# A change to a kernel

A Trainium2 kernel in Tile for eight cores. Each change is traced through the code before it is run; then its result is given, and at the end why.

## The inputs

From the reference program:

~~~python
kernel_name = 'mk_macaron_d1_jaxref_r2_50e679'
~~~

The reference program's inputs, by name, type and shape, before any split over the cores:

~~~text
L0_attn_x: bfloat16 [4, 4096, 512]
L0_attn_qkv_w: bfloat16 [1536, 512]
L0_attn_qkv_b: bfloat16 [1536]
L0_attn_rpb: bfloat16 [16, 25]
L0_attn_proj_w: bfloat16 [512, 512]
L0_attn_proj_b: bfloat16 [512]
L0_ffn_weight: bfloat16 [512, 512]
L0_ffn_bias: bfloat16 [512]
~~~

## The kernel

This version passes the check below.

~~~python
import concourse.bass as bass
from concourse import mybir
from concourse.libnrt import PhysicalAddress, get_dma_mask_from_physical, logical_to_physical_core_id
from concourse.masks import make_identity
A = mybir.AluOpType
F32 = mybir.dt.float32
BF = mybir.dt.bfloat16
I16 = mybir.dt.int16
ET = mybir.EngineType
ACT = mybir.ActivationFunctionType
AX = mybir.AxisListType.X
NTOK = 16384
OWN = 2048
HALO = 6
LOC = OWN + 2 * HALO
QH = 52
QP = 2 * QH
NB = 10
KPAD = 2092
QPAD = NB * 2 * QP
SCALE = 32 ** -0.5
EPS = 1e-5
def input_shard_spec():
    return {}
def kernel(tc, ins, outs):
    nc = tc.nc
    xin = ins["L0_attn_x"].rearrange("b l d -> (b l) d")
    wqkv, bqkv = ins["L0_attn_qkv_w"], ins["L0_attn_qkv_b"]
    rpb, wp, bp = ins["L0_attn_rpb"], ins["L0_attn_proj_w"], ins["L0_attn_proj_b"]
    wf, bf = ins["L0_ffn_weight"], ins["L0_ffn_bias"]
    out = outs[0].rearrange("b l d -> (b l) d")
    pid = nc.partition_id()
    import contextlib
    with contextlib.ExitStack() as es:
        ec = es.enter_context
        const = ec(tc.sbuf_pool(name="const", bufs=1))
        big = ec(tc.sbuf_pool(name="big", bufs=1))
        wk = ec(tc.sbuf_pool(name="wk", bufs=2))
        sm = ec(tc.sbuf_pool(name="sm", bufs=4))
        cp = ec(tc.sbuf_pool(name="cp", bufs=2))
        xld = ec(tc.sbuf_pool(name="xld", bufs=4))
        pmm = ec(tc.psum_pool(name="pmm", bufs=2))
        ptr = ec(tc.psum_pool(name="ptr", bufs=2))
        psS = ec(tc.psum_pool(name="psS", bufs=2))
        pso = ec(tc.psum_pool(name="pso", bufs=2))
        def perm_view(ap):
            return ap.rearrange("p (b j) -> p j b", b=16)
        def jb(ap):
            return ap.rearrange("p (j b) -> p j b", b=16)
        gath = nc.dram_tensor("gath", [7, 8, 256, 512], BF)
        wfn = cp.tile([128, 4, 512], BF, name="wn")
        for rt in range(4):
            nc.sync.dma_start(out=wfn[:, rt, :], in_=wf[:, :].rearrange("(b j) i -> j b i", j=32)[8 * rt:8 * rt + 8])
        xcur = {}
        def load_x(g):
            t = xld.tile([128, 2, 512], BF, name="xs")
            nc.sync.dma_start(out=t[:], in_=xin[bass.ds(pid * OWN + 256 * g, 256), :].rearrange("(t p) d -> p t d", p=128))
            xcur[g] = t
        load_x(0)
        xh = big.tile([12, 512], BF, name="xh")
        nc.sync.dma_start(out=xh[0:6, :], in_=xin[bass.ds((pid + 7) % 8 * OWN + (OWN - 6), 6), :])
        nc.sync.dma_start(out=xh[6:12, :], in_=xin[bass.ds((pid + 1) % 8 * OWN, 6), :])
        load_x(1)
        wqn = {}
        def load_wq(c):
            t = cp.tile([128, 4, 512], BF, name="wn")
            nc.scalar.dma_start(out=t[:], in_=wqkv[512 * c:512 * c + 512, :].rearrange("(t p) d -> p t d", p=128))
            wqn[c] = t
        load_wq(0)
        bq = const.tile([128, 12], BF, name="bq")
        nc.scalar.dma_start(out=bq[:], in_=bqkv[:].rearrange("(t p) -> p t", p=128))
        rp = const.tile([16, 25], BF, name="rp")
        nc.scalar.dma_start(out=rp[:], in_=rpb[:, :])
        brow = const.tile([128, 2, 512], BF, name="brow")
        nc.scalar.dma_start(out=brow[:, 0, :], in_=bf[:].unsqueeze(0).broadcast_to([128, 512]))
        nc.scalar.dma_start(out=brow[:, 1, :], in_=bp[:].unsqueeze(0).broadcast_to([128, 512]))
        ident = const.tile([128, 128], BF, name="ident")
        make_identity(nc, ident[:])
        mhalf = const.tile([128, 1], F32, name="mhalf")
        nc.vector.memset(mhalf[:], -0.5)
        bqf = const.tile([128, 12], F32, name="bqf")
        nc.vector.tensor_copy(bqf[:], bq[:])
        hb = const.tile([128, 512], BF, name="hb")
        nc.gpsimd.tensor_scalar(jb(hb[:]), perm_view(brow[:, 0, :]), 0.5, None, A.mult)
        xnT = big.tile([128, 4, KPAD], BF, name="xnT")
        QT = big.tile([128, 4, QPAD], BF, name="QT")
        KT = big.tile([128, 4, KPAD], BF, name="KT")
        aT = QT
        x1 = big.tile([128, 16, 512], BF, name="x1")
        x1h = big.tile([128, 512], BF, name="x1h")
        nc.gpsimd.memset(xnT[:, :, LOC:KPAD], 0.0)
        nc.gpsimd.memset(QT[:, :, OWN:QPAD], 0.0)
        nc.gpsimd.memset(KT[:, :, LOC:KPAD], 0.0)
        NV = 3
        vbuf = []
        for i in range(NV):
            vb = big.tile([128, 16, 33], BF, name=f"vb{i}")
            nc.gpsimd.memset(vb[:, :, 32:33], 1.0)
            vbuf.append(vb)
        NE = 6
        ebuf = []
        en = [0]
        for i in range(NE):
            eb = big.tile([128, 428], BF, name=f"eb{i}")
            nc.gpsimd.memset(eb[:, 416:428], 1.0)
            ebuf.append(eb)
        N = 128
        scr = [nc.dram_tensor(f"scr{k}", [16, 64, N], BF) for k in range(2)]
        er = const.tile([16, 2, N], BF, name="er")
        nc.vector.memset(er[:], 0.0)
        exr = const.tile([16, 25], BF, name="exr")
        nc.scalar.activation(exr[:], rp[:], ACT.Exp)
        rev = const.tile([16, 25], BF, name="rev")
        for idx in range(25):
            nc.gpsimd.tensor_copy(rev[:, 24 - idx:25 - idx], exr[:, idx:idx + 1])
        nc.gpsimd.tensor_copy(er[:, 0, 0:1], rev[:, 18:19])
        nc.gpsimd.tensor_copy(er[:, 0, N - 12:N], rev[:, 6:18])
        nc.gpsimd.tensor_copy(er[:, 1, 0:7], rev[:, 18:25])
        nc.gpsimd.tensor_copy(er[:, 1, N - 18:N], rev[:, 0:18])
        for k in range(2):
            nc.scalar.dma_start(out=scr[k][:, :, :], in_=er[:, k, :].unsqueeze(1).broadcast_to([16, 64, N]))
        tmid = big.tile([128, 4, 4, QH], BF, name="tmid")
        tfull = big.tile([128, 4, 4, 6], BF, name="tfull")
        tfirst = big.tile([128, 4, 4, QH], BF, name="tfirst")
        tlast = big.tile([128, 4, 4, QH], BF, name="tlast")
        def toep(s, i0, n, j):
            flat = s[:, :, :].rearrange("h a n -> h (a n)")
            v = flat[:, 0:64 * (N - 1)].rearrange("h (p m) -> p h m", m=N - 1)
            return v[:, :, i0:i0 + n].rearrange("p (r j) m -> p r j m", j=4)[:, :, j, :]
        for j in range(4):
            for half in range(2):
                nc.sync.dma_start(out=tmid[64 * half:64 * half + 64, j, :, :], in_=toep(scr[0], 0, QH, j))
                nc.sync.dma_start(out=tfull[64 * half:64 * half + 64, j, :, :], in_=toep(scr[1], 14 * half, 6, j))
        pm = const.tile([128, 1], F32, name="pm")
        nc.gpsimd.memset(pm[:], 1.0)
        def keep(p0, lo, hi):
            nc.gpsimd.affine_select(out=pm[p0:p0 + 64, :], in_=pm[p0:p0 + 64, :], pattern=[[0, 1]], compare_op=A.is_ge,
                                    fill=0.0, base=-lo, channel_multiplier=1)
            nc.gpsimd.affine_select(out=pm[p0:p0 + 64, :], in_=pm[p0:p0 + 64, :], pattern=[[0, 1]], compare_op=A.is_ge,
                                    fill=0.0, base=hi, channel_multiplier=-1)
        keep(0, 6, 18)
        keep(64, 13, 25)
        var = big.tile([128, 2, 16, 6], BF, name="var")
        nc.vector.tensor_scalar(var[:, 0, :, :], tfull[:].rearrange("p j r i -> p (j r) i"), pm[:, 0:1], None, A.mult)
        for half, i0 in ((0, 0), (1, 14)):
            nc.vector.tensor_copy(var[64 * half:64 * half + 64, 1, :, :],
                                  tmid[64 * half:64 * half + 64].rearrange("p j r i -> p (j r) i")[:, :, i0:i0 + 6])
        sel = big.tile([128, 16, 6], BF, name="sel")
        nc.sync.dma_start(out=sel[0:64, :, :], in_=var[0:64, bass.ds(pid % 2, 1), :, :].rearrange("p o c i -> p (o c) i"))
        nc.sync.dma_start(out=sel[64:128, :, :], in_=var[64:128, bass.ds((pid + 1) % 2, 1), :, :].rearrange("p o c i -> p (o c) i"))
        nc.gpsimd.tensor_copy(tfirst[:], tmid[:])
        nc.gpsimd.tensor_copy(tlast[:], tmid[:])
        nc.gpsimd.tensor_copy(tfirst[0:64].rearrange("p j r i -> p (j r) i")[:, :, 0:6], sel[0:64, :, :])
        nc.gpsimd.tensor_copy(tlast[64:128].rearrange("p j r i -> p (j r) i")[:, :, 14:20], sel[64:128, :, :])
        def quant(st, y, P, G, rstd=None, post=1.0):
            ab = wk.tile([128, 2, 512], BF, name=f"ab{st}")
            yv = y[0:P, 0:G, :]
            nc.vector.tensor_scalar(ab[0:P, 0:G, :].bitcast(I16), yv.bitcast(I16), 0x7fff, None, A.bitwise_and)
            yield
            t = wk.tile([128, 2, 256], BF, name=f"tree{st}")
            nc.vector.tensor_tensor(t[0:P, 0:G, :], ab[0:P, 0:G, 0:256], ab[0:P, 0:G, 256:512], A.max)
            n = 128
            while n >= 16:
                nc.vector.tensor_tensor(t[0:P, 0:G, 0:n], t[0:P, 0:G, 0:n], t[0:P, 0:G, n:2 * n], A.max)
                n //= 2
            yield
            am = t[0:P, 0:G, 0:16]
            a = sm.tile([128, 2, 16], F32, name="a")
            av = a[0:P, 0:G, :]
            nc.vector.tensor_scalar(av, am, 1.0 / 7.5, 1e-30, A.mult, A.max)
            rf = sm.tile([128, 2, 16], F32, name="rf")
            nc.vector.reciprocal(rf[0:P, 0:G, :], av)
            d = sm.tile([128, 2, 16], BF, name="d")
            nc.vector.tensor_copy(d[0:P, 0:G, :], rf[0:P, 0:G, :])
            sb = sm.tile([128, 2, 16], BF, name="sb")
            sbv = sb[0:P, 0:G, :]
            yield
            v = wk.tile([128, 2, 512], BF, name=f"v{st}")
            for g in range(G):
                nc.gpsimd.tensor_tensor(jb(v[0:P, g, :]), jb(y[0:P, g, :]),
                                        d[0:P, g, :].unsqueeze(1).broadcast_to([P, 32, 16]), A.mult)
            yield
            if rstd is not None:
                s = sm.tile([128, 2, 16], F32, name="s")
                nc.gpsimd.tensor_tensor(s[0:P, 0:G, :], am, rstd[0:P, 0:G].unsqueeze(2).broadcast_to([P, G, 16]), A.mult)
                nc.gpsimd.tensor_scalar(sbv, s[0:P, 0:G, :], 1e-30, None, A.max)
            else:
                nc.gpsimd.tensor_scalar(sbv, av, post, None, A.mult)
            vv = v[0:P, 0:G, :]
            Mv = ab[0:P, 0:G, :]
            nc.vector.tensor_scalar(Mv.bitcast(I16), vv.bitcast(I16), 0x7f80, 0x40, A.bitwise_and, A.bitwise_or)
            nc.vector.tensor_scalar(Mv, Mv, 1.5, 16.0, A.max, A.mult)
            yield
            nc.vector.tensor_tensor(vv, vv, Mv, A.add)
            nc.vector.tensor_tensor(vv, vv, Mv, A.subtract)
            yield
            xd = v
            for g in range(G):
                nc.vector.tensor_tensor(jb(xd[0:P, g, :]), jb(v[0:P, g, :]),
                                        sb[0:P, g, :].unsqueeze(1).broadcast_to([P, 32, 16]), A.mult)
            yield
            return xd
        def run(*gens):
            live = [g for g in gens if g is not None]
            while live:
                for g in list(live):
                    try:
                        next(g)
                    except StopIteration:
                        live.remove(g)
        wfT = const.tile([128, 4, 512], BF, name="wfT")
        wqT = const.tile([128, 4, 1536], BF, name="wqT")
        wpT = const.tile([128, 4, 512], BF, name="wpT")
        def prep_wf(g):
            y = wk.tile([128, 2, 512], BF, name="y0")
            for u in range(2):
                nc.scalar.copy(jb(y[:, u, :]), perm_view(wfn[:, 2 * g + u, :]))
            yield
            wd = yield from quant(0, y, 128, 2, None, post=0.5)
            for u in range(2):
                ps = ptr.tile([128, 4, 128], BF, name="tr")
                for k in range(4):
                    nc.tensor.transpose(ps[:, k, :], wd[:, u, 128 * k:128 * k + 128], ident[:])
                nc.scalar.copy(wfT[:, :, 128 * (2 * g + u):128 * (2 * g + u) + 128], ps[:])
                yield
        def prep_wq(c):
            if c:
                load_wq(c)
            for rt in range(4 * c, 4 * c + 4):
                src = wk.tile([128, 512], BF, name="wpm")
                (nc.gpsimd.tensor_copy if rt % 2 else nc.vector.tensor_copy)(jb(src[:]), perm_view(wqn[c][:, rt % 4, :]))
                ps = ptr.tile([128, 4, 128], BF, name="tr")
                for k in range(4):
                    nc.tensor.transpose(ps[:, k, :], src[:, 128 * k:128 * k + 128], ident[:])
                nc.scalar.copy(wqT[:, :, 128 * rt:128 * rt + 128], ps[:])
                yield
        bpe = const.tile([128, 512], BF, name="bpe")
        def prep_wp():
            wpn = cp.tile([128, 4, 512], BF, name="wn")
            for rt in range(4):
                nc.scalar.dma_start(out=wpn[:, rt, :], in_=wp[:, :].rearrange("(b j) i -> j b i", j=32)[8 * rt:8 * rt + 8])
            for rt in range(4):
                ps = ptr.tile([128, 4, 128], BF, name="tr")
                for k in range(4):
                    nc.tensor.transpose(ps[:, k, :], wpn[:, rt, 128 * k:128 * k + 128], ident[:])
                nc.scalar.copy(wpT[:, :, 128 * rt:128 * rt + 128], ps[:])
                yield
            bvb = wk.tile([128, 4, 128], BF, name="bvb")
            nc.gpsimd.tensor_copy(bvb[:], bq[:, 8:12].unsqueeze(2).broadcast_to([128, 4, 128]))
            ps = pmm.tile([128, 512], F32, name="mm")
            for k in range(4):
                nc.tensor.matmul(ps[:], lhsT=bvb[:, k, :], rhs=wpT[:, k, :], start=(k == 0), stop=(k == 3))
            nc.vector.tensor_tensor(jb(bpe[:]), jb(ps[:]), perm_view(brow[:, 1, :]), A.add)
            yield
        def rstd_from(vals, P, G, scale, eps):
            ve = sm.tile([128, 2], F32, name="ve")
            nc.gpsimd.tensor_scalar(ve[0:P, 0:G], vals, scale, eps, A.mult, A.add)
            rs = sm.tile([128, 2], F32, name="rs")
            nc.gpsimd.tensor_tensor(rs[0:P, 0:G], ve[0:P, 0:G], mhalf[0:P, 0:1].broadcast_to([P, G]), A.pow)
            return rs
        Q2 = 7.5 * 7.5
        def ffn_mm(st, xd, P, G):
            ps = ptr.tile([128, 4, 2, 128], BF, name="tr")
            for g in range(G):
                for k in range(4):
                    nc.tensor.transpose(ps[:, k, g, 0:P], xd[0:P, g, 128 * k:128 * k + 128], ident[0:P, 0:P])
            xT = wk.tile([128, 4, 2, 128], BF, name=f"xT{st}")
            nc.scalar.copy(xT[:, :, 0:G, 0:P], ps[:, :, 0:G, 0:P])
            yield
            for g in range(G):
                po = pmm.tile([128, 512], F32, name="mm")
                for k in range(4):
                    nc.tensor.matmul(po[0:P, :], lhsT=xT[:, k, g, 0:P], rhs=wfT[:, k, :], start=(k == 0), stop=(k == 3))
                yield g, po
        res = {}
        def A1(g):
            halo = g < 0
            P, G = (12, 1) if halo else (128, 2)
            def src(u):
                return xh[:, :] if halo else xcur[g][:, u, :]
            mv = sm.tile([128, 2, 2], F32, name="mv")
            y = wk.tile([128, 2, 512], BF, name="y0")
            nm = sm.tile([128, 2], F32, name="nm")
            for u in range(G):
                st = sm.tile([128, 6], F32, name="st")
                nc.vector.bn_stats(st[0:P, :], src(u))
                nc.vector.bn_aggr(mv[0:P, u, :], st[0:P, :])
            nc.vector.tensor_scalar(nm[0:P, 0:G], mv[0:P, 0:G, 0], -1.0, None, A.mult)
            yield
            for u in range(G):
                nc.scalar.activation(jb(y[0:P, u, :]), perm_view(src(u)), ACT.Identity, bias=nm[0:P, u:u + 1])
            rs = rstd_from(mv[0:P, 0:G, 1], P, G, Q2, Q2 * EPS)
            yield
            xd = yield from quant(0, y, P, G, rs)
            xb = wk.tile([128, 2, 512], BF, name="xb")
            for u in range(G):
                nc.gpsimd.tensor_tensor(jb(xb[0:P, u, :]), perm_view(src(u)), jb(hb[0:P, :]), A.add)
            res["A", g] = (xd, xb)
        def A2(g):
            halo = g < 0
            P, G = (12, 1) if halo else (128, 2)
            xd, xb = res.pop(("A", g))
            sums = sm.tile([128, 2], F32, name="sums")
            ssq = sm.tile([128, 2], F32, name="ssq")
            nm2 = sm.tile([128, 2], F32, name="nm2")
            dsts = [x1h[0:P, :]] if halo else [x1[:, 2 * g + u, :] for u in range(G)]
            for it in ffn_mm(0, xd, P, G):
                if it is None:
                    yield
                    continue
                u, po = it
                nc.vector.scalar_tensor_tensor(dsts[u], po[0:P, :], 1.0, xb[0:P, u, :], A.mult, A.add, accum_out=sums[0:P, u:u + 1])
                yield
            nc.vector.tensor_scalar(nm2[0:P, 0:G], sums[0:P, 0:G], -1.0 / 512, None, A.mult)
            for u in range(G):
                jk = wk.tile([128, 512], BF, name="jk")
                nc.scalar.activation(jk[0:P, :], dsts[u], ACT.Square, bias=nm2[0:P, u:u + 1], accum_out=ssq[0:P, u:u + 1])
            yield
            rs2 = rstd_from(ssq[0:P, 0:G], P, G, 1.0 / 512, EPS)
            yield
            xn = wk.tile([128, 2, 512], BF, name="xn")
            for u in range(G):
                nc.vector.tensor_scalar(xn[0:P, u, :], dsts[u], nm2[0:P, u:u + 1], rs2[0:P, u:u + 1], A.add, A.mult)
            yield
            ps = ptr.tile([128, 4, 2, 128], BF, name="tr")
            for u in range(G):
                for k in range(4):
                    nc.tensor.transpose(ps[:, k, u, 0:P], xn[0:P, u, 128 * k:128 * k + 128], ident[0:P, 0:P])
            if halo:
                nc.scalar.copy(xnT[:, :, 0:6], ps[:, :, 0, 0:6])
                nc.scalar.copy(xnT[:, :, OWN + 6:OWN + 12], ps[:, :, 0, 6:12])
            else:
                c = 6 + 256 * g
                nc.scalar.copy(xnT[:, :, c:c + 256], ps[:].rearrange("p k u t -> p k (u t)"))
                for u in range(G):
                    nc.gpsimd.tensor_tensor(dsts[u], dsts[u], bpe[:], A.add)
            yield
        def B(g):
            c0, n = 6 + 256 * g, 256
            for r2 in range(2):
                ps = pmm.tile([128, 2, 256], F32, name="mm")
                for rr in range(2):
                    r = 2 * r2 + rr
                    for k in range(4):
                        nc.tensor.matmul(ps[:, rr, :], lhsT=wqT[:, k, 128 * r:128 * r + 128], rhs=xnT[:, k, c0:c0 + n],
                                         start=(k == 0), stop=(k == 3))
                for rr in range(2):
                    r = 2 * r2 + rr
                    nc.scalar.activation(QT[:, r, c0 - 6:c0 - 6 + n], ps[:, rr, :], ACT.Identity, bias=bqf[:, r:r + 1])
                yield
                ps = pmm.tile([128, 2, 256], F32, name="mm")
                for rr in range(2):
                    r = 4 + 2 * r2 + rr
                    for k in range(4):
                        nc.tensor.matmul(ps[:, rr, :], lhsT=wqT[:, k, 128 * r:128 * r + 128], rhs=xnT[:, k, c0:c0 + n],
                                         start=(k == 0), stop=(k == 3))
                nc.scalar.copy(KT[:, 2 * r2:2 * r2 + 2, c0:c0 + n], ps[:])
                yield
        def Bhalo():
            ps = pmm.tile([128, 4, 2, 6], F32, name="mm")
            for r in range(4):
                for e, c0 in enumerate((0, OWN + 6)):
                    for k in range(4):
                        nc.tensor.matmul(ps[:, r, e, :], lhsT=wqT[:, k, 512 + 128 * r:512 + 128 * r + 128],
                                         rhs=xnT[:, k, c0:c0 + 6], start=(k == 0), stop=(k == 3))
            for e, c0 in enumerate((0, OWN + 6)):
                nc.scalar.copy(KT[:, :, c0:c0 + 6], ps[:, :, e, :])
            yield
        def C(b):
            Es = []
            vbs = []
            for pr in range(2):
                q0 = QP * (2 * b + pr)
                vb = vbuf[(2 * b + pr) % NV]
                ps = pmm.tile([128, 512], F32, name="mm")
                for k in range(4):
                    for half in range(2):
                        s0 = q0 + QH * half
                        nc.tensor.matmul(ps[64 * half:64 * half + 64, :], lhsT=xnT[:, k, s0:s0 + 64],
                                         rhs=wqT[:, k, 1024:1536], start=(k == 0), stop=(k == 3))
                nc.scalar.copy(vb[:, :, 0:32], ps[:].rearrange("p (h d) -> p h d", h=16))
                vbs.append(vb)
                yield
            for jp in range(2):
                sp = [psS.tile([128, 2, 4, QH], F32, name="S") for _ in range(2)]
                for pr in range(2):
                    for r in range(4):
                        for half in range(2):
                            s0 = QP * (2 * b + pr) + QH * half
                            for jj in range(2):
                                j = 2 * jp + jj
                                nc.tensor.matmul(sp[jj][64 * half:64 * half + 64, pr, r, :],
                                                 lhsT=KT[32 * j:32 * j + 32, r, s0:s0 + 64],
                                                 rhs=QT[32 * j:32 * j + 32, r, s0:s0 + QH], start=True, stop=True)
                yield
                for jj in range(2):
                    j = 2 * jp + jj
                    Ef = ebuf[en[0] % NE]
                    en[0] += 1
                    E = Ef[:, 0:416].rearrange("p (a r q) -> p a r q", a=2, r=4)
                    nc.scalar.activation(E, sp[jj][:], ACT.Exp, scale=SCALE)
                    if b in (0, NB - 1):
                        for pr in range(2):
                            tab = tfirst if (b == 0 and pr == 0) else (tlast if (b == NB - 1 and pr == 1) else tmid)
                            nc.vector.tensor_tensor(E[:, pr], E[:, pr], tab[:, j], A.mult)
                    else:
                        nc.vector.tensor_tensor(E, E, tmid[:, j].unsqueeze(1).broadcast_to([128, 2, 4, QH]), A.mult)
                    Es.append(Ef)
                    yield
            for pr in range(2):
                q0 = QP * (2 * b + pr)
                at = wk.tile([128, 16, 32], BF, name="at")
                for hf in range(2):
                    po = pso.tile([128, 8, 33], F32, name="po")
                    for hh in range(8):
                        h = 8 * hf + hh
                        j, r = h % 4, h // 4
                        for half in range(2):
                            e0 = QH * (4 * pr + r)
                            nc.tensor.matmul(po[64 * half:64 * half + 64, hh, :], lhsT=Es[j][64 * half:64 * half + 64, e0:e0 + 64],
                                             rhs=vbs[pr][64 * half:64 * half + 64, h, :], start=True, stop=True)
                    rc = sm.tile([128, 8], F32, name="rc")
                    nc.vector.reciprocal(rc[:], po[:, :, 32])
                    nc.vector.tensor_tensor(at[:, 8 * hf:8 * hf + 8, :], po[:, :, 0:32],
                                            rc[:].unsqueeze(2).broadcast_to([128, 8, 32]), A.mult)
                    yield
                ps2 = ptr.tile([128, 4, 128], BF, name="tr")
                for k in range(4):
                    nc.tensor.transpose(ps2[:, k, :], at[:, 4 * k:4 * k + 4, :].rearrange("p h d -> p (h d)"), ident[:])
                for half in range(2):
                    nc.scalar.copy(aT[:, :, q0 + QH * half:q0 + QH * half + QH], ps2[:, :, 64 * half:64 * half + QH])
                yield
        def D1(t2):
            G = 2
            sums = sm.tile([128, 2], F32, name="sums")
            ssq = sm.tile([128, 2], F32, name="ssq")
            nm2 = sm.tile([128, 2], F32, name="nm2")
            x2 = wk.tile([128, 2, 512], BF, name="x2")
            y = wk.tile([128, 2, 512], BF, name="y1")
            for g in range(G):
                t = 2 * t2 + g
                ps = pmm.tile([128, 512], F32, name="mm")
                for k in range(4):
                    nc.tensor.matmul(ps[:], lhsT=aT[:, k, 128 * t:128 * t + 128], rhs=wpT[:, k, :], start=(k == 0), stop=(k == 3))
                nc.vector.scalar_tensor_tensor(x2[:, g, :], ps[:], 1.0, x1[:, t, :], A.mult, A.add, accum_out=sums[:, g:g + 1])
                yield
            nc.vector.tensor_scalar(nm2[:, 0:G], sums[:, 0:G], -1.0 / 512, None, A.mult)
            for g in range(G):
                nc.vector.tensor_scalar(y[:, g, :], x2[:, g, :], nm2[:, g:g + 1], None, A.add)
                jk = wk.tile([128, 512], BF, name="jk")
                nc.scalar.activation(jk[:], x2[:, g, :], ACT.Square, bias=nm2[:, g:g + 1], accum_out=ssq[:, g:g + 1])
            yield
            rs = rstd_from(ssq[:, 0:G], 128, G, Q2 / 512, Q2 * EPS)
            xd = yield from quant(1, y, 128, G, rs)
            for g in range(G):
                nc.gpsimd.tensor_tensor(x2[:, g, :], x2[:, g, :], hb[:], A.add)
            res["D", t2] = (xd, x2)
        def D2(t2):
            xd, x2 = res.pop(("D", t2))
            mine = cp.tile([128, 2, 512], BF, name="mine")
            for it in ffn_mm(1, xd, 128, 2):
                if it is None:
                    yield
                    continue
                g, po = it
                nc.vector.tensor_tensor(mine[:, g, :].rearrange("p (b j) -> p j b", b=16), jb(po[:]), jb(x2[:, g, :]), A.add)
                yield
            to_rank0(t2, mine)
            yield
        def to_rank0(c, mine):
            for arm in tc.SwitchCoreId([ET.Pool, ET.SP]):
                rank, base = arm.logical % 8, arm.logical - arm.logical % 8
                pas = [PhysicalAddress.from_phys(logical_to_physical_core_id(base + r, arm.node_id_4), node_id=arm.node_id_4)
                       for r in range(8)]
                masks = [get_dma_mask_from_physical(p.phys, pas[0].phys) for p in pas]
                if rank:
                    cc.remote_dma(gath[rank - 1, c].rearrange("(t p) d -> p t d", p=128), mine[:], remote_sem=cc.sems[c],
                                  pid=pas[0].pnc, routing_id=pas[0].rid, dma_engine_mask=masks[rank])
                else:
                    if c == 0:
                        cc.wait_entry_barrier(synchronizes=[gath[:, :, :, :]])
                    nc.sync.dma_start(out=out[256 * c:256 * c + 256, :].rearrange("(t p) d -> p t d", p=128), in_=mine[:])
                    cc.wait_inc(cc.sems[c], sum(m.bit_count() for m in masks[1:]), acquire=[gath[:, :, :, :]])
                    for r in range(7):
                        nc.sync.dma_start(out=out[OWN * (r + 1) + 256 * c:OWN * (r + 1) + 256 * c + 256, :], in_=gath[r, c])
        def chain(*gens):
            for g in gens:
                yield from g
        run(prep_wf(0))
        run(prep_wf(1), prep_wq(0))
        run(A1(-1), prep_wq(1))
        run(A1(0), prep_wq(2))
        run(A2(-1))
        run(prep_wp())
        bwin = {0: [0], 1: [1], 2: [2], 3: [3], 4: [4, 5], 5: [6], 6: [7], 7: [8, 9]}
        cc = ec(tc.collective(replica_groups=[list(range(8))], shared_outs=[gath[:, :, :, :]], sems=8))
        for s in range(1, 13):
            if s + 1 < 8:
                load_x(s + 1)
            gens = []
            if 0 <= s - 6 < 8:
                gens.append(D2(s - 6))
            if 0 <= s - 5 < 8:
                gens.append(D1(s - 5))
            if 0 <= s - 3 < 8:
                gens.append(chain(*[C(b) for b in bwin[s - 3]]))
            if s == 2:
                run(Bhalo())
            if 0 <= s - 2 < 8:
                gens.append(B(s - 2))
            if 0 <= s - 1 < 8:
                gens.append(A2(s - 1))
            if s < 8:
                gens.append(A1(s))
            run(*gens)
        run(D2(7))
~~~

## The check

Each version is built for the chip and then run in the instruction-level simulator with its race detector on. The run must end, and the outputs must be finite and agree with the reference within bounds. A version can fail by a data race, a semaphore race, a deadlock, NaN or inf, wrong values, a read of memory that it has not written, or a refusal by the build. The simulator fills memory that was never written with NaN and refuses most reads of bytes that still belong to an earlier tile. Tile gives a tile its slot at its first write; tiles of one tag take their slots in the order in which the code first writes them, while other ready work may be reordered; a deadlock over slots is found when the kernel is built.

## Change 1, to the kernel above

~~~diff
--- before.py
+++ after.py
@@ -36,7 +36,8 @@
         const = ec(tc.sbuf_pool(name="const", bufs=1))
         big = ec(tc.sbuf_pool(name="big", bufs=1))
         wk = ec(tc.sbuf_pool(name="wk", bufs=2))
-        sm = ec(tc.sbuf_pool(name="sm", bufs=4))
+        wa = ec(tc.sbuf_pool(name="wa", bufs=3))
+        sm = ec(tc.sbuf_pool(name="sm", bufs=6))
         cp = ec(tc.sbuf_pool(name="cp", bufs=2))
         xld = ec(tc.sbuf_pool(name="xld", bufs=4))
         pmm = ec(tc.psum_pool(name="pmm", bufs=2))
@@ -61,6 +62,7 @@
         nc.sync.dma_start(out=xh[0:6, :], in_=xin[bass.ds((pid + 7) % 8 * OWN + (OWN - 6), 6), :])
         nc.sync.dma_start(out=xh[6:12, :], in_=xin[bass.ds((pid + 1) % 8 * OWN, 6), :])
         load_x(1)
+        load_x(2)
         wqn = {}
         def load_wq(c):
             t = cp.tile([128, 4, 512], BF, name="wn")
@@ -81,7 +83,6 @@
         bqf = const.tile([128, 12], F32, name="bqf")
         nc.vector.tensor_copy(bqf[:], bq[:])
         hb = const.tile([128, 512], BF, name="hb")
-        nc.gpsimd.tensor_scalar(jb(hb[:]), perm_view(brow[:, 0, :]), 0.5, None, A.mult)
         xnT = big.tile([128, 4, KPAD], BF, name="xnT")
         QT = big.tile([128, 4, QPAD], BF, name="QT")
         KT = big.tile([128, 4, KPAD], BF, name="KT")
@@ -104,67 +105,63 @@
             eb = big.tile([128, 428], BF, name=f"eb{i}")
             nc.gpsimd.memset(eb[:, 416:428], 1.0)
             ebuf.append(eb)
-        N = 128
-        scr = [nc.dram_tensor(f"scr{k}", [16, 64, N], BF) for k in range(2)]
-        er = const.tile([16, 2, N], BF, name="er")
-        nc.vector.memset(er[:], 0.0)
-        exr = const.tile([16, 25], BF, name="exr")
-        nc.scalar.activation(exr[:], rp[:], ACT.Exp)
-        rev = const.tile([16, 25], BF, name="rev")
-        for idx in range(25):
-            nc.gpsimd.tensor_copy(rev[:, 24 - idx:25 - idx], exr[:, idx:idx + 1])
-        nc.gpsimd.tensor_copy(er[:, 0, 0:1], rev[:, 18:19])
-        nc.gpsimd.tensor_copy(er[:, 0, N - 12:N], rev[:, 6:18])
-        nc.gpsimd.tensor_copy(er[:, 1, 0:7], rev[:, 18:25])
-        nc.gpsimd.tensor_copy(er[:, 1, N - 18:N], rev[:, 0:18])
-        for k in range(2):
-            nc.scalar.dma_start(out=scr[k][:, :, :], in_=er[:, k, :].unsqueeze(1).broadcast_to([16, 64, N]))
         tmid = big.tile([128, 4, 4, QH], BF, name="tmid")
         tfull = big.tile([128, 4, 4, 6], BF, name="tfull")
         tfirst = big.tile([128, 4, 4, QH], BF, name="tfirst")
         tlast = big.tile([128, 4, 4, QH], BF, name="tlast")
-        def toep(s, i0, n, j):
-            flat = s[:, :, :].rearrange("h a n -> h (a n)")
-            v = flat[:, 0:64 * (N - 1)].rearrange("h (p m) -> p h m", m=N - 1)
-            return v[:, :, i0:i0 + n].rearrange("p (r j) m -> p r j m", j=4)[:, :, j, :]
-        for j in range(4):
-            for half in range(2):
-                nc.sync.dma_start(out=tmid[64 * half:64 * half + 64, j, :, :], in_=toep(scr[0], 0, QH, j))
-                nc.sync.dma_start(out=tfull[64 * half:64 * half + 64, j, :, :], in_=toep(scr[1], 14 * half, 6, j))
-        pm = const.tile([128, 1], F32, name="pm")
-        nc.gpsimd.memset(pm[:], 1.0)
-        def keep(p0, lo, hi):
-            nc.gpsimd.affine_select(out=pm[p0:p0 + 64, :], in_=pm[p0:p0 + 64, :], pattern=[[0, 1]], compare_op=A.is_ge,
-                                    fill=0.0, base=-lo, channel_multiplier=1)
-            nc.gpsimd.affine_select(out=pm[p0:p0 + 64, :], in_=pm[p0:p0 + 64, :], pattern=[[0, 1]], compare_op=A.is_ge,
-                                    fill=0.0, base=hi, channel_multiplier=-1)
-        keep(0, 6, 18)
-        keep(64, 13, 25)
-        var = big.tile([128, 2, 16, 6], BF, name="var")
-        nc.vector.tensor_scalar(var[:, 0, :, :], tfull[:].rearrange("p j r i -> p (j r) i"), pm[:, 0:1], None, A.mult)
-        for half, i0 in ((0, 0), (1, 14)):
-            nc.vector.tensor_copy(var[64 * half:64 * half + 64, 1, :, :],
-                                  tmid[64 * half:64 * half + 64].rearrange("p j r i -> p (j r) i")[:, :, i0:i0 + 6])
-        sel = big.tile([128, 16, 6], BF, name="sel")
-        nc.sync.dma_start(out=sel[0:64, :, :], in_=var[0:64, bass.ds(pid % 2, 1), :, :].rearrange("p o c i -> p (o c) i"))
-        nc.sync.dma_start(out=sel[64:128, :, :], in_=var[64:128, bass.ds((pid + 1) % 2, 1), :, :].rearrange("p o c i -> p (o c) i"))
-        nc.gpsimd.tensor_copy(tfirst[:], tmid[:])
-        nc.gpsimd.tensor_copy(tlast[:], tmid[:])
-        nc.gpsimd.tensor_copy(tfirst[0:64].rearrange("p j r i -> p (j r) i")[:, :, 0:6], sel[0:64, :, :])
-        nc.gpsimd.tensor_copy(tlast[64:128].rearrange("p j r i -> p (j r) i")[:, :, 14:20], sel[64:128, :, :])
-        def quant(st, y, P, G, rstd=None, post=1.0):
-            ab = wk.tile([128, 2, 512], BF, name=f"ab{st}")
+        def tables():
+            N = 128
+            scr = [nc.dram_tensor(f"scr{k}", [16, 64, N], BF) for k in range(2)]
+            er = const.tile([16, 2, N], BF, name="er")
+            nc.vector.memset(er[:], 0.0)
+            exr = const.tile([16, 25], BF, name="exr")
+            nc.scalar.activation(exr[:], rp[:], ACT.Exp)
+            rev = const.tile([16, 25], BF, name="rev")
+            for idx in range(25):
+                nc.gpsimd.tensor_copy(rev[:, 24 - idx:25 - idx], exr[:, idx:idx + 1])
+            nc.gpsimd.tensor_copy(er[:, 0, 0:1], rev[:, 18:19])
+            nc.gpsimd.tensor_copy(er[:, 0, N - 12:N], rev[:, 6:18])
+            nc.gpsimd.tensor_copy(er[:, 1, 0:7], rev[:, 18:25])
+            nc.gpsimd.tensor_copy(er[:, 1, N - 18:N], rev[:, 0:18])
+            for k in range(2):
+                nc.scalar.dma_start(out=scr[k][:, :, :], in_=er[:, k, :].unsqueeze(1).broadcast_to([16, 64, N]))
+            def toep(s, i0, n, j):
+                flat = s[:, :, :].rearrange("h a n -> h (a n)")
+                v = flat[:, 0:64 * (N - 1)].rearrange("h (p m) -> p h m", m=N - 1)
+                return v[:, :, i0:i0 + n].rearrange("p (r j) m -> p r j m", j=4)[:, :, j, :]
+            for j in range(4):
+                for half in range(2):
+                    nc.sync.dma_start(out=tmid[64 * half:64 * half + 64, j, :, :], in_=toep(scr[0], 0, QH, j))
+                    nc.sync.dma_start(out=tfull[64 * half:64 * half + 64, j, :, :], in_=toep(scr[1], 14 * half, 6, j))
+            pm = const.tile([128, 1], F32, name="pm")
+            nc.gpsimd.memset(pm[:], 1.0)
+            def keep(p0, lo, hi):
+                nc.gpsimd.affine_select(out=pm[p0:p0 + 64, :], in_=pm[p0:p0 + 64, :], pattern=[[0, 1]], compare_op=A.is_ge,
+                                        fill=0.0, base=-lo, channel_multiplier=1)
+                nc.gpsimd.affine_select(out=pm[p0:p0 + 64, :], in_=pm[p0:p0 + 64, :], pattern=[[0, 1]], compare_op=A.is_ge,
+                                        fill=0.0, base=hi, channel_multiplier=-1)
+            keep(0, 6, 18)
+            keep(64, 13, 25)
+            var = big.tile([128, 2, 16, 6], BF, name="var")
+            nc.vector.tensor_scalar(var[:, 0, :, :], tfull[:].rearrange("p j r i -> p (j r) i"), pm[:, 0:1], None, A.mult)
+            for half, i0 in ((0, 0), (1, 14)):
+                nc.vector.tensor_copy(var[64 * half:64 * half + 64, 1, :, :],
+                                      tmid[64 * half:64 * half + 64].rearrange("p j r i -> p (j r) i")[:, :, i0:i0 + 6])
+            sel = big.tile([128, 16, 6], BF, name="sel")
+            nc.sync.dma_start(out=sel[0:64, :, :], in_=var[0:64, bass.ds(pid % 2, 1), :, :].rearrange("p o c i -> p (o c) i"))
+            nc.sync.dma_start(out=sel[64:128, :, :], in_=var[64:128, bass.ds((pid + 1) % 2, 1), :, :].rearrange("p o c i -> p (o c) i"))
+            nc.gpsimd.tensor_copy(tfirst[:], tmid[:])
+            nc.gpsimd.tensor_copy(tlast[:], tmid[:])
+            nc.gpsimd.tensor_copy(tfirst[0:64].rearrange("p j r i -> p (j r) i")[:, :, 0:6], sel[0:64, :, :])
+            nc.gpsimd.tensor_copy(tlast[64:128].rearrange("p j r i -> p (j r) i")[:, :, 14:20], sel[64:128, :, :])
+        def quant(st, y, P, G, rstd=None, post=1.0, veng=None):
+            veng = veng or nc.gpsimd
+            ab = (wk if st else wa).tile([128, 2, 512], BF, name=f"ab{st}")
             yv = y[0:P, 0:G, :]
-            nc.vector.tensor_scalar(ab[0:P, 0:G, :].bitcast(I16), yv.bitcast(I16), 0x7fff, None, A.bitwise_and)
-            yield
-            t = wk.tile([128, 2, 256], BF, name=f"tree{st}")
-            nc.vector.tensor_tensor(t[0:P, 0:G, :], ab[0:P, 0:G, 0:256], ab[0:P, 0:G, 256:512], A.max)
-            n = 128
-            while n >= 16:
-                nc.vector.tensor_tensor(t[0:P, 0:G, 0:n], t[0:P, 0:G, 0:n], t[0:P, 0:G, n:2 * n], A.max)
-                n //= 2
-            yield
-            am = t[0:P, 0:G, 0:16]
+            amt = sm.tile([128, 2, 16], F32, name="am")
+            am = amt[0:P, 0:G, :]
+            nc.vector.tensor_reduce(am, yv.rearrange("p g (j b) -> p g b j", b=16), AX, A.max, apply_absolute_value=True)
+            yield
             a = sm.tile([128, 2, 16], F32, name="a")
             av = a[0:P, 0:G, :]
             nc.vector.tensor_scalar(av, am, 1.0 / 7.5, 1e-30, A.mult, A.max)
@@ -175,9 +172,9 @@
             sb = sm.tile([128, 2, 16], BF, name="sb")
             sbv = sb[0:P, 0:G, :]
             yield
-            v = wk.tile([128, 2, 512], BF, name=f"v{st}")
-            for g in range(G):
-                nc.gpsimd.tensor_tensor(jb(v[0:P, g, :]), jb(y[0:P, g, :]),
+            v = wa.tile([128, 2, 512], BF, name=f"v{st}")
+            for g in range(G):
+                veng.tensor_tensor(jb(v[0:P, g, :]), jb(y[0:P, g, :]),
                                         d[0:P, g, :].unsqueeze(1).broadcast_to([P, 32, 16]), A.mult)
             yield
             if rstd is not None:
@@ -212,11 +209,11 @@
         wqT = const.tile([128, 4, 1536], BF, name="wqT")
         wpT = const.tile([128, 4, 512], BF, name="wpT")
         def prep_wf(g):
-            y = wk.tile([128, 2, 512], BF, name="y0")
+            y = wk.tile([128, 2, 512], BF, name="y1")
             for u in range(2):
                 nc.scalar.copy(jb(y[:, u, :]), perm_view(wfn[:, 2 * g + u, :]))
             yield
-            wd = yield from quant(0, y, 128, 2, None, post=0.5)
+            wd = yield from quant(1, y, 128, 2, None, post=0.5, veng=nc.gpsimd if g else nc.vector)
             for u in range(2):
                 ps = ptr.tile([128, 4, 128], BF, name="tr")
                 for k in range(4):
@@ -228,7 +225,7 @@
                 load_wq(c)
             for rt in range(4 * c, 4 * c + 4):
                 src = wk.tile([128, 512], BF, name="wpm")
-                (nc.gpsimd.tensor_copy if rt % 2 else nc.vector.tensor_copy)(jb(src[:]), perm_view(wqn[c][:, rt % 4, :]))
+                nc.scalar.copy(jb(src[:]), perm_view(wqn[c][:, rt % 4, :]))
                 ps = ptr.tile([128, 4, 128], BF, name="tr")
                 for k in range(4):
                     nc.tensor.transpose(ps[:, k, :], src[:, 128 * k:128 * k + 128], ident[:])
@@ -273,13 +270,13 @@
                     nc.tensor.matmul(po[0:P, :], lhsT=xT[:, k, g, 0:P], rhs=wfT[:, k, :], start=(k == 0), stop=(k == 3))
                 yield g, po
         res = {}
-        def A1(g):
+        def A1(g, veng=None):
             halo = g < 0
             P, G = (12, 1) if halo else (128, 2)
             def src(u):
                 return xh[:, :] if halo else xcur[g][:, u, :]
             mv = sm.tile([128, 2, 2], F32, name="mv")
-            y = wk.tile([128, 2, 512], BF, name="y0")
+            y = wa.tile([128, 2, 512], BF, name="y0")
             nm = sm.tile([128, 2], F32, name="nm")
             for u in range(G):
                 st = sm.tile([128, 6], F32, name="st")
@@ -291,15 +288,15 @@
                 nc.scalar.activation(jb(y[0:P, u, :]), perm_view(src(u)), ACT.Identity, bias=nm[0:P, u:u + 1])
             rs = rstd_from(mv[0:P, 0:G, 1], P, G, Q2, Q2 * EPS)
             yield
-            xd = yield from quant(0, y, P, G, rs)
-            xb = wk.tile([128, 2, 512], BF, name="xb")
-            for u in range(G):
-                nc.gpsimd.tensor_tensor(jb(xb[0:P, u, :]), perm_view(src(u)), jb(hb[0:P, :]), A.add)
-            res["A", g] = (xd, xb)
+            xd = yield from quant(0, y, P, G, rs, veng=veng)
+            res["A", g] = (xd, src)
         def A2(g):
             halo = g < 0
             P, G = (12, 1) if halo else (128, 2)
-            xd, xb = res.pop(("A", g))
+            xd, src = res.pop(("A", g))
+            xb = wa.tile([128, 2, 512], BF, name="xb")
+            for u in range(G):
+                nc.gpsimd.tensor_tensor(jb(xb[0:P, u, :]), perm_view(src(u)), jb(hb[0:P, :]), A.add)
             sums = sm.tile([128, 2], F32, name="sums")
             ssq = sm.tile([128, 2], F32, name="ssq")
             nm2 = sm.tile([128, 2], F32, name="nm2")
@@ -430,12 +427,12 @@
                 for half in range(2):
                     nc.scalar.copy(aT[:, :, q0 + QH * half:q0 + QH * half + QH], ps2[:, :, 64 * half:64 * half + QH])
                 yield
-        def D1(t2):
+        def D1(t2, veng=None):
             G = 2
             sums = sm.tile([128, 2], F32, name="sums")
             ssq = sm.tile([128, 2], F32, name="ssq")
             nm2 = sm.tile([128, 2], F32, name="nm2")
-            x2 = wk.tile([128, 2, 512], BF, name="x2")
+            x2 = wa.tile([128, 2, 512], BF, name="x2")
             y = wk.tile([128, 2, 512], BF, name="y1")
             for g in range(G):
                 t = 2 * t2 + g
@@ -451,7 +448,7 @@
                 nc.scalar.activation(jk[:], x2[:, g, :], ACT.Square, bias=nm2[:, g:g + 1], accum_out=ssq[:, g:g + 1])
             yield
             rs = rstd_from(ssq[:, 0:G], 128, G, Q2 / 512, Q2 * EPS)
-            xd = yield from quant(1, y, 128, G, rs)
+            xd = yield from quant(1, y, 128, G, rs, veng=veng)
             for g in range(G):
                 nc.gpsimd.tensor_tensor(x2[:, g, :], x2[:, g, :], hb[:], A.add)
             res["D", t2] = (xd, x2)
@@ -486,31 +483,34 @@
         def chain(*gens):
             for g in gens:
                 yield from g
-        run(prep_wf(0))
-        run(prep_wf(1), prep_wq(0))
-        run(A1(-1), prep_wq(1))
-        run(A1(0), prep_wq(2))
+        run(prep_wf(0), prep_wf(1), A1(0, nc.vector), prep_wq(0))
+        nc.gpsimd.tensor_scalar(jb(hb[:]), perm_view(brow[:, 0, :]), 0.5, None, A.mult)
+        run(A1(1), A1(-1), prep_wq(1), prep_wq(2))
+        tables()
+        run(A2(0), A1(2), prep_wp())
         run(A2(-1))
-        run(prep_wp())
         bwin = {0: [0], 1: [1], 2: [2], 3: [3], 4: [4, 5], 5: [6], 6: [7], 7: [8, 9]}
         cc = ec(tc.collective(replica_groups=[list(range(8))], shared_outs=[gath[:, :, :, :]], sems=8))
-        for s in range(1, 13):
+        for s in range(2, 13):
             if s + 1 < 8:
                 load_x(s + 1)
             gens = []
-            if 0 <= s - 6 < 8:
+            if s == 12:
+                gens += [D2(6), D2(7)]
+            elif s >= 6:
                 gens.append(D2(s - 6))
-            if 0 <= s - 5 < 8:
+            if s == 11:
+                gens += [D1(6, nc.vector), D1(7)]
+            elif 5 <= s < 11:
                 gens.append(D1(s - 5))
-            if 0 <= s - 3 < 8:
+            if 3 <= s < 11:
                 gens.append(chain(*[C(b) for b in bwin[s - 3]]))
             if s == 2:
                 run(Bhalo())
-            if 0 <= s - 2 < 8:
+            if s < 10:
                 gens.append(B(s - 2))
-            if 0 <= s - 1 < 8:
+            if s < 9:
                 gens.append(A2(s - 1))
-            if s < 8:
-                gens.append(A1(s))
+            if s < 7:
+                gens.append(A1(s + 1))
             run(*gens)
-        run(D2(7))
~~~

### Trace

1. The hunks in order.
 - Pools: new `wa` with bufs=3; `sm` goes from 4 to 6.
 - `load_x(2)` is preloaded, a third `xs` tile.
 - The write of `hb` moves down.
 - The table code becomes `tables()`.
 - `quant`: the tree of maxima becomes one `tensor_reduce` into `am` (F32). `ab0` and both `v` tags move to `wa`, and `veng` selects the engine for `v`.
 - `prep_wf` uses tags `y1`, `ab1`, `v1`; `prep_wq` copies on ScalarE.
 - `A1` no longer makes `xb`; it hands `src` to `A2`, which makes `xb`.
 - `D1` takes `x2` from `wa`.
 - The schedule is rewritten: merged prologue, loop from s=2, `A1(s + 1)`, doubled `D1` at s=11 and doubled `D2` at s=12.

2. Space. In bytes per partition, `big` holds xnT 16736, QT 16640, KT 16736, x1 16384, xh and x1h 2048, vb 3168, eb about 5184, three Toeplitz tables 4992, and tfull, var and sel 768, about 82.7 K in all. `const` is about 25.7 K. `wk` has ab1, y1, xT0, xT1 and xn at 2048 and wpm, bvb, jk and at at 1024, so 14336 × 2 = 28672. `wa` has six tags × 2048 × 3 = 36864. `sm` is about 928 × 6 = 5568, `cp` 12288, `xld` 8192. The sum is about 200 000 bytes. The Trainium skill's SBUF page gives about 208 KiB usable, or 212 992 bytes. It fits by about 13 K. PSUM is unchanged: four tags × 2 slots = 8 banks.

3. Does the reduce compute the same groups? The tree folded 512 columns down to 16, leaving column index mod 16. The new view `"p g (j b) -> p g b j"` with b=16 puts the 32 values of one residue innermost, and `AX` reduces those. The absolute value was the mask `0x7fff`; now `apply_absolute_value=True` does it. Output `[P,G,16]` matches. The input has three free dims with steps 512, 1 and 16. The maximum of bf16 values held in F32 is exact. `am` is then read by `nc.vector.tensor_scalar(av, am, ...)` and by the GpSimd product for `s`, both SBUF operands. The argument order `AX, A.max` is the one thing the printed code cannot confirm.

4. `ab` loses its first write. Who writes it now? `nc.vector.tensor_scalar(Mv.bitcast(I16), vv.bitcast(I16), ...)` covers exactly `[0:P, 0:G, :]` before `Mv` is read. It closes there.

5. `hb`. The write comes after the first `run`. That run holds `prep_wf`, `A1(0)` and `prep_wq(0)`, and `A1` no longer names `hb`. First reader is `A2(0)` in the third run, after the write. Likewise `tables()` precedes s=3, where `C(0)` first reads `tfirst` and `tmid`; its own body keeps the old order.

6. `bpe` is the sharp question: `run(A2(0), A1(2), prep_wp())` puts the reader first in the list, where previously `prep_wp` had finished. Rounds of `prep_wp`: 1 to 4 transpose rt 0 to 3, and round 5 writes `bpe`. Rounds of `A2(0)`: 1 makes `xb` and `xT`; 2 and 3 do the two matmul groups; 4 does `nm2` and Square; 5 does `rs2`; 6 does `xn`; 7 does transposes and `nc.gpsimd.tensor_tensor(dsts[u], dsts[u], bpe[:], A.add)`. Round 7 is traced after round 5, so the dependency is the true read after write.

7. `wfT` in `A2(0)`: both `prep_wf` generators end in the first run. `wqT`: quarters 1 and 2 end in the second run, ahead of `Bhalo` and `B(0)` at s=2. `wpT` is filled in rounds 1 to 4 before its matmul in round 5.

8. `wn` (2 slots) in order: wfn, wq0, wq1, wq2, wpn. wq1 needs wfn released, and wfn's readers are the `prep_wf` copies in run 1. wq2 needs wq0, read only in run 1. wpn needs wq1, read in run 2. No reader of an old tile depends on a newer one.

9. `xs` (4 slots) now lives until `A2`. Tiles 0, 1, 2 are preloaded; s=2 loads 3. At s=3, `load_x(4)` takes tile 0's place, whose last reader is `A2(0)` before the loop. At s=6, `load_x(7)` needs tile 3, last read by `A2(3)` at s=4. `src` in `res` closes over its own `g`, so `xcur[g]` is the right tile. `A1(s + 1)` reads the tile loaded at the top of the same step.

10. `v0` (3 slots) spans `A1` to `A2`. First writes run 0, 1, -1, 2, 3, and so on. `A1(2)` needs tile 0, whose readers are the transposes in round 1 of `A2(0)`, first in that run. `A2(-1)` then frees its tile. At s=2, tiles 1, 2 and the new 3 are live; middle trip s=5 has 4, 5, 6. `A2(s-1)` does not depend on `A1(s+1)`, so there is no cycle. `y0` and `ab0` end within `A1`, and `xb` within `A2`.

11. The tail. At s=11, `D2(5)` reads x2(5) and v1(5) while `D1(6)` and `D1(7)` make two more: three of three slots, with tile 4 freed at s=10. `y1` and `ab1` need two of two, earlier ones being finished. At s=12, `D2(6)` and `D2(7)` take two `xT1`; `mine(7)` waits on the send of `mine(5)`, already traced. `mm` and `tr` tiles are consumed before the next yield, so neither is held across generators.

12. `sm` with 6: s=11 has two quants, the first run three, and `rs` has three per step. No tag approaches six live tiles waiting on one another.

13. Coverage: `A2` handles 0, then 1 to 7 at s=2 to 8; `B` 0 to 7 at s=2 to 9; `C` at s=3 to 10; `D1` 0 to 5 at s=5 to 10, then 6 and 7; `D2` 0 to 5 at s=6 to 11, then 6 and 7. `D1(7)` at s=11 reads aT columns 1792 to 2047, written by `C(8)` and `C(9)` at s=10. The lags between B, C and D1 are as before, or longer.

14. Collective: each `c` keeps its own `cc.sems[c]`. In round 4 of s=12 `to_rank0(6)` precedes `to_rank0(7)`. The other ranks wait on rank 0 nowhere except through the entry barrier before chunk 0, so rank 0's waits can be met.

15. Legality: `veng=nc.vector` takes SBUF operands starting at partition 0, so the VectorE two-input quadrant hazard does not arise. ScalarE's copy in `prep_wq` is SBUF to SBUF.

16. Weighing: no fault found. The riskiest new access is the read of `bpe` in the shared run, closed by round 7 against round 5; next are the three `v0` slots, closed by `A2` having its transposes in round 1. The remaining doubt is the call form of `tensor_reduce`. The forecast is that the version passes.

Verdict before the run: it passes the check (chance of passing: 88 in 100).

### Result

The version passed the check.

## Why change 1 passed

A near version deadlocked:

~~~text
concourse.bass_interp.DeadlockException: Deadlock detected!
Tile x2_9231 (needed by I-9238, InstTensorScalarPtr from kernel.py::442) is waiting for a slot of tag 'x2' (without tag= or offset=, a tile's tag is its name) of pool 'wk' (bufs=2); all of that tag's slots are held by x2_7731, x2_9220.
Tile mm_9257 (needed by I-9258, InstMatmult from kernel.py::270) is waiting for a slot of tag 'mm' (without tag= or offset=, a tile's tag is its name) of pool 'pmm' (bufs=2); all of that tag's slots are held by mm_9233, mm_9251.
If the tiles on a line above must be live at the same time, raise bufs= for their tag or give some of them another tag.
[cut]
~~~

From that version to this one:

~~~diff
--- before.py
+++ after.py
@@ -173,5 +173,5 @@
             sbv = sb[0:P, 0:G, :]
             yield
-            v = (wk if st else wa).tile([128, 2, 512], BF, name=f"v{st}")
+            v = wa.tile([128, 2, 512], BF, name=f"v{st}")
             for g in range(G):
                 veng.tensor_tensor(jb(v[0:P, g, :]), jb(y[0:P, g, :]),
@@ -290,12 +290,12 @@
             yield
             xd = yield from quant(0, y, P, G, rs, veng=veng)
+            res["A", g] = (xd, src)
+        def A2(g):
+            halo = g < 0
+            P, G = (12, 1) if halo else (128, 2)
+            xd, src = res.pop(("A", g))
             xb = wa.tile([128, 2, 512], BF, name="xb")
             for u in range(G):
                 nc.gpsimd.tensor_tensor(jb(xb[0:P, u, :]), perm_view(src(u)), jb(hb[0:P, :]), A.add)
-            res["A", g] = (xd, xb)
-        def A2(g):
-            halo = g < 0
-            P, G = (12, 1) if halo else (128, 2)
-            xd, xb = res.pop(("A", g))
             sums = sm.tile([128, 2], F32, name="sums")
             ssq = sm.tile([128, 2], F32, name="ssq")
@@ -433,5 +433,5 @@
             ssq = sm.tile([128, 2], F32, name="ssq")
             nm2 = sm.tile([128, 2], F32, name="nm2")
-            x2 = wk.tile([128, 2, 512], BF, name="x2")
+            x2 = wa.tile([128, 2, 512], BF, name="x2")
             y = wk.tile([128, 2, 512], BF, name="y1")
             for g in range(G):
~~~

The tight place is s=11, where `gens += [D1(6, nc.vector), D1(7)]` runs beside `D2(5)`. Three `x2` tiles are then live: D1(5)'s, which `D2(5)` still reads in `jb(x2[:, g, :])`, and the two new ones. `x2 = wa.tile(...)` with bufs=3 holds all three.

The near version kept `x2` in `wk` with bufs=2. Counting ids in code order, x2_7731 is D1(5)'s tile and x2_9220 D1(6)'s. x2_9231 is D1(7)'s, first written by its `scalar_tensor_tensor`, I-9238. That write waits for x2_7731, which `D2(5)` releases only after its g=1 add. The add needs mm_9257, filled from I-9258. But mm_9233 and mm_9251 are D1(7)'s two matmul results, both held until its blocked adds read them. That closes the cycle. The diff's other two hunks move `v1` and `xb`; no printed line of the message names either tag.

The deciding rule comes from the message and the check's text: a tile takes a slot at its first write and keeps it until its accessors finish. In the kernel before the change the loop also ran D1 beside D2, but one D1 per step, so two `x2` slots were enough. The deadlock was found at the build, so nothing reached a chip.

The trace in hindsight. The forecast was right. Step 11 decided it: "three of three slots" for x2 is the count that matters. For v1 it is not shown to matter: `D2(5)` reads that tile only in its first-round transposes, which wait for no `mm` slot.

Step 11 also says "consumed before the next yield, so neither is held across generators". The consumption is only traced by then: the near version, with the same `pmm` lines, has mm_9233 and mm_9251 held while `D2(5)` waits. Here the third `x2` slot makes it harmless.

Step 13, "as before, or longer", is false for D1(7): it moved from s=12 to s=11, so its distance from `C(9)` at s=10 fell from two steps to one, still a later step. Step 7's "quarters" of `wqT` are thirds: each `prep_wq(c)` fills 512 of 1536 columns; its order argument stands.

Step 14 leans on collective code that the diff does not touch. The pass settles the `tensor_reduce` call form and the space sum in the simulator's build.

To carry over. When two instances of a pipeline stage are merged into one step, count the live tiles of every tag that crosses stages, including the one the next stage still reads, and check whether a writer blocked on a slot also holds PSUM tiles that this reader needs.
